# A change to a kernel

A Trainium2 kernel in raw Bass. Each change is traced through the code before it is run; then its result is given, and at the end why.

## The inputs

From the reference program:

~~~python
kernel_name = 'mk_flamingo_gated_d1_seqx_r8_52c833'
~~~

The reference program's inputs, by name, type and shape:

~~~text
x: float32 [64, 64, 256]
ctx_512: float32 [64, 64, 64]
g_xattn: float32 [1]
g_ffn: float32 [1]
L0_xattn_Wq: float32 [256, 256]
L0_xattn_Wkv_expand: float32 [512, 64]
L0_xattn_Wout: float32 [256, 256]
L0_ffn_W_up: float32 [1024, 256]
L0_ffn_b_up: float32 [1024]
L0_ffn_W_down: float32 [128, 1024]
L0_ffn_b_down: float32 [128]
L0_ffn_W_q: float32 [1024, 128]
L0_ffn_keys: float32 [8, 45, 2, 64]
L0_ffn_down_embed: float32 [2048, 128]
L0_ffn_up_embed: float32 [2048, 256]
~~~

## The kernel

This version passes the check below. Parts that the changes do not touch are left out, as marked.

~~~python
import concourse.bass as bass
from concourse import mybir
from contextlib import ExitStack
TOKENS, DM, CTX = 4096, 256, 64
SEQ, HEADS, HD = 64, 16, 16
DUP, DP = 1024, 128
RH, NK, K8 = 8, 45, 8
SLOTS = RH * K8
NE, R = 2048, 128
C = NE // R
TILE = 128
TILES = TOKENS // TILE
Q = TILE // 2
EPS = 1e-5
MASKED = -1e30
def flamingo_layer(nc, x, ctx_512, g_xattn, g_ffn, Wq, Wkv, Wout, W_up, b_up, W_down, b_down, W_r,
                   keys, down_embed, up_embed, out):
    F, H, U = mybir.dt.float32, mybir.dt.bfloat16, mybir.dt.uint32
# ... lines 19 to 24 left out
    with es:
        def sb(name, shape, dt=F):
# ... lines 27 to 29 left out
        ident = sb("ident", [128, 128])
# ... lines 31 to 34 left out
        a_iota = sb("a_iota", [128, K8, 2 * SLOTS], H)
        p_iota = sb("p_iota", [128, 1])
        minus_half = sb("minus_half", [128, 1])
        gates = sb("gates", [128, 2])
# ... lines 39 to 41 left out
        WkvT = sb("WkvT", [2 * CTX, 2 * DM])
        WoT = sb("WoT", [128, 2, DM])
        WupT = sb("WupT", [128, 2, DUP])
        WdT = sb("WdT", [128, DUP // 128, DP])
        simW = sb("simW", [DP, 2, RH * NK])
# ... lines 47 to 66 left out
        P = sb("P", [128, HEADS, SEQ])
        PT = sb("PT", [128, 8, TILE])
        up_act = sb("up_act", [128, 8, TILE])
# ... lines 70 to 75 left out
        xn2T = sb("xn2T", [128, 2, TILE])
        up_pre = P[:, :, :].rearrange("p h k -> p (h k)").rearrange("p (a t) -> p a t", a=8)
        up_t = up_act
# ... lines 79 to 86 left out
        top_rep = sb("top_rep", [128, K8, 2 * RH, K8], H)
        sums = sb("sums", [128, RH, K8, K8])
        best = sb("best", [128, RH, K8])
        besti = sb("besti", [128, RH, K8], U)
        ab_i = sb("ab_i", [128, 2, SLOTS], U)
        ab_h = sb("ab_h", [128, 2 * SLOTS], H)
        eq = sb("eq", [128, K8, 2 * SLOTS], H)
        xy = sb("xy", [128, 2, SLOTS])
        e_i = sb("e_i", [128, SLOTS], U)
        rc_i = sb("rc_i", [128, 2, SLOTS], U)
        r_h = sb("r_h", [128, SLOTS], H)
        sm_in = sb("sm_in", [128, 2, 2, SLOTS])
        dif = sb("dif", [128, RH, K8])
        ex = sb("ex", [128, RH, K8])
# ... lines 101 to 112 left out
        u_l = sb("u_l", [128, Q])
        u_ll = sb("u_ll", [128, Q])
# ... lines 115 to 125 stand in the diff
        wup_n = z_flat[0].rearrange("p (a k) -> p a k", a=8)
        wdn_n = z_flat[1][:, 0:DUP]
        wr_n = zl_flat[1][:, 0:1024].rearrange("p (h n) -> p h n", h=8)
        keys_n = zl_flat[1][:, 1024:2048].rearrange("p (h n) -> p h n", h=8)
# ... lines 130 to 136 stand in the diff
            "wo_pe x1_ok lstats lstats2 leps_ok lrstd_ok xn2_ok x2T_pe x2T_sb "
            "up_pe0 up_pe1 pre0 pre1 tanh0 tanh1 act0 act1 hid_pe hid_sb sim_pe0 sim_pe1 sim_sb0 sim_sb1 "
# ... lines 139 to 144 left out
        class Tile:
            def __init__(self, eng, t):
                self.eng, self.t, self.pair = eng, t, t // 2
            def wait(self, name):
                self.eng.wait_ge(S[name], self.t + 1)
            def wait_dma(self, name, n=1):
                self.eng.wait_ge(S[name], 16 * n * (self.t + 1))
            def wait_dma_side(self, name):
                self.eng.wait_ge(S[name], 16 * (self.pair + 1))
            def free(self, name, n=1):
                if self.t > 0:
                    self.eng.wait_ge(S[name], n * self.t)
# ... lines 157 to 159 left out
            def free_dma_side(self, name):
                if self.pair > 0:
                    self.eng.wait_ge(S[name], 16 * self.pair)
# ... lines 163 to 166 left out
        def start(eng, turn, i):
            one_turn(eng, turn, i)
# ... lines 169 to 174 left out
            return ap.bitcast(H)[:, :, 1::2]
# ... lines 176 to 183 stand in the diff
                    yield "wup_in", 1, [wup_n[:, 4 * g + o, k * 128:k * 128 + 128] for o in range(4)], \
                        WupT[:, k, 512 * g:512 * g + 512].rearrange("p (o m) -> p o m", o=4), 1.0
            for g in range(2):
                yield "wdn_in", 1, [wdn_n[:, 128 * (4 * g + o):128 * (4 * g + o) + 128] for o in range(4)], \
                    WdT[:, 4 * g:4 * g + 4, :], 0.5
            for g in range(4):
                yield "de_in", 1, [de_n[:, 4 * g + o, :] for o in range(4)], \
# ... lines 191 to 210 stand in the diff
            def turn(L, A, Fw, B, Ct, side):
                if L:
                    ls = 1 - side
                    L.free2("x1_ok")
                    sp.dma_start(xt[:, ls, :], x_d[L.t:L.t + 1, :, :].rearrange("a p d -> p (a d)")).then_inc(S[f"x_in{ls}"], 16)
                    L.free2("xT_pe")
                    sp.dma_start(ct[:, ls, :, :], ctx_d[L.t:L.t + 1, :, :].rearrange("a p d -> p a d").to_broadcast([128, 2, CTX])).then_inc(S[f"ctx_in{ls}"], 16)
                if B:
                    B.wait("rh_ok")
                    for half in range(2):
                        sp.dma_start(rows_d[side, :, half, :], r_h[half * Q:half * Q + Q, :]).then_inc(S["rows_out"], 16)
                    B.wait_dma("rows_out", 2)
# ... lines 223 to 231 left out
                    for part in range(2):
                        qs = slice(part * Q // 2, (part + 1) * Q // 2)
                        B.wait(f"hotrT{part}")
                        sp.dma_start_transpose(hot_r[:, qs, :], hot_rT[:, qs, :].rearrange("r q s -> r (q s)")).then_inc(S[f"hotr_in{part}"], 16)
                if Ct:
                    Ct.wait("y_ok")
                    sp.dma_start(out_d[Ct.t:Ct.t + 1, :, :].rearrange("a p d -> p (a d)"), x1k[:, 1 - side, :])\
                        .then_inc(S[f"y_out{1 - side}"], 16)
# ... lines 240 to 260 stand in the diff
                sp.wait_ge(S[f"y_out{side}"], 16 * (TILES // 2))
        @block.gpsimd
        def _(pool):
            def turn(L, A, Fw, B, Ct, side):
# ... lines 265 to 295 left out
            for s in range(2):
                rows = causal[s * SEQ:s * SEQ + SEQ, :, :]
                step(nc.gpsimd.affine_select(out=rows, in_=rows, compare_op=ALU.is_ge, fill=MASKED,
                                             base=0, pattern=[[0, 8], [-1, SEQ]], channel_multiplier=1))
            for s in range(2):
                rows = head_of[s * 64:s * 64 + 64, :]
                step(nc.gpsimd.affine_select(out=rows, in_=rows, compare_op=ALU.is_ge, fill=0.0,
                                             base=0, pattern=[[-HD, 4]], channel_multiplier=1))
                step(nc.gpsimd.affine_select(out=rows, in_=rows, compare_op=ALU.is_ge, fill=0.0,
# ... lines 305 to 316 stand in the diff
            def turn(L, A, Fw, B, Ct, side):
                def copy(dst, src, done, scale=1.0):
                    nc.scalar.activation(dst, src, ACT.Copy, scale=scale).then_inc(S[done], 1)
                def up_bias(n):
# ... lines 321 to 334 stand in the diff
                    A.wait("v_pe")
                    A.free("rT_pe")
# ... lines 337 to 339 left out
                    last.then_inc(S[f"v_sb{odd}"], 1)
                def similarities(s):
                    Fw.free2("top_i")
                    Fw.wait(f"sim_pe{s}")
# ... lines 344 to 350 stand in the diff
                        h = 8 * (n // 4) + 4 * half + n % 4
                        last = nc.scalar.activation(P[:, h, :], bS[half][:, SEQ * n:SEQ * n + SEQ], ACT.Exp, bias=smax[:, h:h + 1],
# ... lines 353 to 369 left out
                if A:
# ... lines 371 to 375 left out
                    copy(ctxT[:, :, :, :], bT[:, 256:384].rearrange("l (b k) -> l b k", b=2)
                         .unsqueeze(2).to_broadcast([2 * CTX, 2, 2, SEQ]), "ctxT_sb")
                if B:
# ... lines 379 to 388 stand in the diff
                if A:
                    A.wait("q_pe")
                    A.free("s_pe")
# ... lines 392 to 402 stand in the diff
                    values(0)
                    values(1)
                if B:
# ... lines 406 to 414 stand in the diff
                if Fw:
                    Fw.wait("hid_pe")
                    Fw.free("z_pe3")
                    nc.scalar.activation(hT[:, :], bD[:, 0:TILE], ACT.Identity, bias=bdn_sb[:, 0:1]).then_inc(S["hid_sb"], 1)
                if A:
                    probs_T(0)
                    probs_T(1)
# ... lines 422 to 427 stand in the diff
                if A:
# ... lines 429 to 434 stand in the diff
                    z_copy(2)
# ... lines 436 to 443 left out
                if B:
                    B.wait("sm_pe")
                    B.free2("hotc")
                    for half in range(2):
                        rows, cols = slice(half * 64, half * 64 + 64), slice(half * Q, half * Q + Q)
                        src = bT[rows, 256:512].rearrange("p (n t) -> p n t", n=2)
# ... lines 450 to 452 left out
                if A:
# ... lines 454 to 468 stand in the diff
            def turn(L, A, Fw, B, Ct, side):
                cs = 1 - side
                def gathered(k):
# ... lines 472 to 477 left out
                    for half in range(2):
                        rows = slice(64 * half, 64 * half + 64)
# ... lines 480 to 486 left out
                def hot_T(part):
                    qs = slice(part * Q // 2, (part + 1) * Q // 2)
                    B.wait_dma(f"rows_in{part}")
                    nc.vector.tensor_scalar(hot_rT[:, qs, :], hot_rT[:, qs, :], p_iota[:, 0:1], None, ALU.is_equal).then_inc(S[f"hotrT{part}"], 1)
                def coef_parts(n):
                    Ct.wait(f"uh{n + 1}")
                    Ct.free("w_pe3")
                    for half in range(2):
                        rows = slice(64 * half, 64 * half + 64)
# ... lines 496 to 499 left out
                def scores_max(half):
                    A.wait("s_pe")
                    nc.vector.reduce_max(smax[:, :].rearrange("p (a g h) -> p g a h", a=2, g=2)[:, half, :, :],
                                         bS[half][:, :].rearrange("p (a h k) -> p a h k", a=2, h=4), AX.X,
                                         negate=True).then_inc(S[f"max{half}"], 1)
# ... lines 505 to 562 stand in the diff
                    gathered(1)
# ... lines 564 to 566 left out
                    gathered_sum(2)
# ... lines 568 to 577 stand in the diff
                if Ct:
                    Ct.wait("u_ok")
                    nc.vector.tensor_copy(u_h[:, 0, :, :], u[:, :].unsqueeze(2).to_broadcast([128, Q, 2])).then_inc(S["uh1"], 1)
                    Ct.wait("uh1")
                    nc.vector.tensor_tensor(u_l[:, :], u[:, :], u_h[:, 0, :, 0], ALU.subtract).then_inc(S["ul_ok"], 1)
                    Ct.wait("ul_ok")
                    nc.vector.tensor_copy(u_h[:, 1, :, :], u_l[:, :].unsqueeze(2).to_broadcast([128, Q, 2])).then_inc(S["uh2"], 1)
                if Ct:
                    Ct.wait("uh2")
                    nc.vector.tensor_tensor(u_h[:, 2, :, :], u_l[:, :].unsqueeze(2).to_broadcast([128, Q, 2]), u_h[:, 1, :, :], ALU.subtract).then_inc(S["uh3"], 1)
# ... lines 588 to 590 left out
                if A:
# ... lines 592 to 597 stand in the diff
                        last = nc.vector.max(top[:, l, :], sims[:, 1 - side, l, :])
                    last.then_inc(S["top_v"], 1)
                if Fw:
                    Fw.wait("top_v")
                    nc.vector.tensor_tensor(sums[:, :, :, :],
                                            top[:, 0:RH, :].unsqueeze(3).to_broadcast([128, RH, K8, K8]),
                                            top[:, RH:2 * RH, :].unsqueeze(2).to_broadcast([128, RH, K8, K8]), ALU.add).then_inc(S["sums_ok"], 1)
                if B:
                    B.wait("ex_ok")
                    nc.vector.reduce_sum(exs[:, :, 0], ex[:, :, :], AX.X).then_inc(S["exs_ok"], 1)
                    B.wait("exs_ok")
                    nc.vector.reciprocal(exr[:, :, :], exs[:, :, :]).then_inc(S["exr_ok"], 1)
                if B:
                    B.wait("rci_ok")
                    B.free("sm_pe")
                    nc.vector.tensor_copy(sm_in[:, 0, :, :], rc_i[:, 1:2, :].to_broadcast([128, 2, SLOTS])).then_inc(S["rdup_ok"], 1)
                if B:
# ... lines 615 to 619 left out
                    last.then_inc(S["p_ok"], 1)
# ... lines 621 to 626 left out
                if L:
                    L.wait("stats2")
                    nc.vector.tensor_scalar(veps[:, :], mv[:, 1:2], EPS, None, ALU.add).then_inc(S["eps_ok"], 1)
                if B:
                    hot_T(0)
                    hot_T(1)
# ... lines 633 to 638 stand in the diff
                    A.wait("x1_ok")
                    nc.vector.bn_stats(st6b[:, :], x1[:, side, :]).then_inc(S["lstats"], 1)
                if A:
# ... lines 642 to 644 left out
                    nc.vector.tensor_scalar(vepsb[:, :], mvb[:, 1:2], EPS, None, ALU.add).then_inc(S["leps_ok"], 1)
                if L:
                    L.wait("rstd_ok")
                    L.free("xT_pe")
                    nc.vector.tensor_scalar(xn1[:, :], xt[:, 1 - side, :], mv[:, 0:1], rstd[:, 0:1], ALU.subtract, ALU.mult).then_inc(S["xn_ok"], 1)
# ... lines 650 to 654 left out
                if Fw:
# ... lines 656 to 658 left out
                    last.then_inc(S["best_v"], 1)
                if Fw:
                    Fw.wait("best_v")
                    for h in range(RH):
                        last = nc.vector.max_index(besti[:, h, :], best[:, h, :], sums[:, h, :, :].rearrange("p a b -> p (a b)"))
                    last.then_inc(S["best_i"], 1)
# ... lines 665 to 669 left out
                if Ct:
                    Ct.wait("out_pe")
                    Ct.wait("x1k_ok")
# ... lines 673 to 691 stand in the diff
                    if k % 2 == 0:
# ... lines 693 to 714 left out
                    last.then_inc(S[f"w_pe{k}"], 1)
# ... lines 716 to 725 stand in the diff
                    A.wait("q_sb")
# ... lines 727 to 734 stand in the diff
                        for g in range(2):
                            rows = slice(64 * g, 64 * g + 64)
# ... lines 737 to 740 left out
                def dense(n):
                    Fw.wait("hid_sb")
                    if n >= 2:
                        Fw.wait(f"z_sb{n - 2}")
                    elif A:
                        A.wait(f"exp{n}")
                    for m in range(4):
                        c = 4 * n + m
                        last = mm(bS[n % 2][:, 128 * m:128 * m + 128], deT[:, R * c:R * c + R], hT[:, :], start=True, stop=True)
                    last.then_inc(S[f"z_pe{n}"], 1)
# ... lines 751 to 768 left out
                if A:
# ... lines 770 to 772 left out
                        Ct.wait("sm_ok")
# ... lines 774 to 780 stand in the diff
                    A.wait("ctxT_sb")
                    A.free("x1_ok")
                    for m in range(2):
                        mm(bD[:, 256 + 128 * m:384 + 128 * m], WkvT[0:CTX, 128 * m:128 * m + 128], ctxT[0:CTX, :, 0, :], start=True, stop=True)
                    for m in range(2):
# ... lines 786 to 793 stand in the diff
                        rows = slice(CTX * s, CTX * s + CTX)
                        A.free(f"pt_sb{s}")
# ... lines 796 to 800 left out
                if Ct:
# ... lines 802 to 816 stand in the diff
                        last = mm(bD[:, 0:TILE], WdT[:, c, :], up_act[:, c, :], start=(c == 0), stop=(c == DUP // 128 - 1))
# ... lines 818 to 823 stand in the diff
                if A:
# ... lines 825 to 836 left out
                    for a in range(2):
# ... lines 838 to 846 stand in the diff
                    scatter(1)
                    scatter(2)
                if Ct:
# ... lines 850 to 858 stand in the diff
                    B.wait("rdup_ok")
                    B.wait("p_ok")
                    for n in range(2):
                        last = nc.tensor.transpose(bT[:, 256 + 128 * n:384 + 128 * n], sm_in[:, n, :, :].rearrange("p a s -> p (a s)"), ident[:, :])
# ... lines 863 to 904 stand in the diff
        "L0_ffn_up_embed"]
# ... lines 906 to 920 left out
~~~

## The check

Each version is built for the chip and then run in the instruction-level simulator with its race detector on. The run must end, and the outputs must be finite and agree with the reference within bounds. A version can fail by a data race, a semaphore race, a deadlock, NaN or inf, wrong values, a read of memory that it has not written, or a refusal by the build. The simulator fills memory that was never written with NaN and refuses most reads of bytes that still belong to an earlier tile.

## Change 1, to the kernel above

~~~diff
--- before.py
+++ after.py
@@ -115,11 +115,12 @@
         u_h = sb("u_h", [128, 3, Q, 2], H)
         uc = sb("uc", [128, 3, Q, 2 * C], H)
         coef = sb("coef", [R, C, 2, Q])
+        up_pre_fill = coef[:, :, :, :].rearrange("r c h q -> r (c h q)")[:, 0:DUP].rearrange("p (a t) -> p a t", a=8)
         banks = [es.enter_context(nc.psum_tensor(f"bank{i}", [128, 512], F)) for i in range(8)]
         bT, bD, bG0, bG1, bS0, bS1, bP0, bP1 = banks
         bG, bS, bP = (bG0, bG1), (bS0, bS1), (bP0, bP1)
         wq_n = P[:, 0:8, :].rearrange("p h k -> p (h k)").rearrange("p (a k) -> p a k", a=2)
-        wo_n = P[:, 8:16, :].rearrange("p h k -> p (h k)").rearrange("p (a k) -> p a k", a=2)
+        wo_n = up_act[:, 0:4, :].rearrange("p a t -> p (a t)").rearrange("p (a k) -> p a k", a=2)
         wkv_n = PT[:, 0:4, :].rearrange("p a (b k) -> p a b k", b=2)
         z_flat = [z[:, n, :, :].rearrange("p t c -> p (t c)") for n in range(2)]
         zl_flat = [zl[:, n, :, :].rearrange("p t c -> p (t c)") for n in range(2)]
@@ -130,7 +131,7 @@
         de_n = zl_flat[0].rearrange("p (c d) -> p c d", c=C)
         keysT = z_flat[1][:, 1024:2048].rearrange("p (h n) -> p h n", h=8)[:, :, 0:NK]
         S = {n: sem(n) for n in (
-            "wq_in wkvo_in wup_in wdn_in router_in de_in ue_in small_in "
+            "wq_in wkv_in wo_in wup_in wdn_in router_in de_in ue_in small_in "
             "const_step ident_ok consts gate_done wT_pe wT_dve wT_act simw_pe simw_done "
             "x_in0 x_in1 ctx_in0 ctx_in1 stats stats2 eps_ok rstd_ok xn_ok xT_pe xT_sb ctxT_sb q_pe v_pe q_sb v_sb0 v_sb1 "
             "kdiag s_pe max0 max1 exp0 exp1 pt_pe0 pt_pe1 pt_sb0 pt_sb1 av_pe rinv_ok rw_ok rT_pe rT_sb o_ok "
@@ -176,8 +177,9 @@
         def weight_groups():
             yield "wq_in", 1, [wq_n[:, o, k * 128:k * 128 + 128] for k in range(2) for o in range(2)], \
                 WqT[:, :, :].rearrange("p k (o m) -> p (k o) m", o=2), HD ** -0.5
-            yield "wkvo_in", 3, [wkv_n[:, o, :, :].rearrange("p b k -> p (b k)") for o in range(4)], WkvT[:, :].rearrange("p (o m) -> p o m", o=4), 1.0
-            yield "wkvo_in", 3, [wo_n[:, o, k * 128:k * 128 + 128] for k in range(2) for o in range(2)], \
+            yield "wkv_in", 2, [wkv_n[:, o, :, :].rearrange("p b k -> p (b k)") for o in range(4)], \
+                WkvT[:, :].rearrange("p (o m) -> p o m", o=4), 1.0
+            yield "wo_in", 1, [wo_n[:, o, k * 128:k * 128 + 128] for k in range(2) for o in range(2)], \
                 WoT[:, :, :].rearrange("p k (o m) -> p (k o) m", o=2), 1.0
             for k in range(2):
                 for g in range(2):
@@ -191,20 +193,22 @@
                     deT[:, 512 * g:512 * g + 512].rearrange("p (o m) -> p o m", o=4), 1.0
             for g in range(2):
                 yield "router_in", 3, [keys_n[0:NK, 4 * g + o, :] for o in range(4)], keysT[:, 4 * g:4 * g + 4, :], 1.0
-        ATTENTION, OTHERS = range(0, 3), range(3, len(list(weight_groups())))
-        def move_weights(eng, odd, numbers):
-            for n, (_, _, srcs, dst, scale) in enumerate(weight_groups()):
-                if n % 2 != odd or n not in numbers:
-                    continue
-                eng.wait_ge(S["wT_pe"], n + 1)
-                rows, w = srcs[0].shape[1], srcs[0].shape[0]
-                src = banks[n % 8][0:rows, :].rearrange("p (a w) -> p a w", w=128)[:, 0:len(srcs), 0:w]
-                if odd:
-                    nc.scalar.activation(dst, src, ACT.Copy, scale=scale).then_inc(S["wT_act"], 1)
-                elif scale == 1.0:
-                    nc.vector.tensor_copy(dst, src).then_inc(S["wT_dve"], 1)
-                else:
-                    nc.vector.tensor_scalar(dst, src, scale, None, ALU.mult).then_inc(S["wT_dve"], 1)
+        groups = list(weight_groups())
+        WQ, WKV, WO, WUP, WDN, DE, KEYS = 0, 1, 2, range(3, 7), range(7, 9), range(9, 13), range(13, 15)
+        BY_ACT = [WKV, *DE, *KEYS]
+        def weights_bank(n):
+            return bG[n % 2]
+        def copy_weights(eng, n):
+            _, _, srcs, dst, scale = groups[n]
+            eng.wait_ge(S["wT_pe"], n + 1)
+            rows, w = srcs[0].shape[1], srcs[0].shape[0]
+            src = weights_bank(n)[0:rows, :].rearrange("p (a w) -> p a w", w=128)[:, 0:len(srcs), 0:w]
+            if n in BY_ACT:
+                nc.scalar.activation(dst, src, ACT.Copy, scale=scale).then_inc(S["wT_act"], 1)
+            elif scale == 1.0:
+                nc.vector.tensor_copy(dst, src).then_inc(S["wT_dve"], 1)
+            else:
+                nc.vector.tensor_scalar(dst, src, scale, None, ALU.mult).then_inc(S["wT_dve"], 1)
         block = es.enter_context(nc.Block())
         @block.sync
         def _(sp):
@@ -240,21 +244,21 @@
             sp.dma_start(wq_n, Wq.rearrange("(a p) k -> p a k", p=128)).then_inc(S["wq_in"], 16)
             start(sp, turn, 0)
             for rows in range(2):
-                sp.dma_start(wkv_n[:, :, rows, :], Wkv.rearrange("(a p) k -> p a k", p=128)).then_inc(S["wkvo_in"], 16)
+                sp.dma_start(wkv_n[:, :, rows, :], Wkv.rearrange("(a p) k -> p a k", p=128)).then_inc(S["wkv_in"], 16)
+            sp.dma_start(wo_n, Wout.rearrange("(a p) k -> p a k", p=128)).then_inc(S["wo_in"], 16)
+            sp.dma_start(wup_n, W_up.rearrange("(a p) k -> p a k", p=128)).then_inc(S["wup_in"], 16)
+            start(sp, turn, 1)
+            sp.dma_start(gates[:, 0:1], g_xattn.rearrange("(a b) -> a b", b=1).to_broadcast([128, 1])).then_inc(S["small_in"], 16)
+            sp.dma_start(gates[:, 1:2], g_ffn.rearrange("(a b) -> a b", b=1).to_broadcast([128, 1])).then_inc(S["small_in"], 16)
             sp.dma_start(bup_sb[:, :], b_up.rearrange("(a p) -> p a", p=128), allow_slow_non_contiguous=True).then_inc(S["small_in"], 16)
             sp.dma_start(bdn_sb[:, :], b_down.rearrange("(p a) -> p a", a=1)).then_inc(S["small_in"], 16)
-            sp.dma_start(gates[:, 0:1], g_xattn.rearrange("(a b) -> a b", b=1).to_broadcast([128, 1])).then_inc(S["small_in"], 16)
-            sp.dma_start(gates[:, 1:2], g_ffn.rearrange("(a b) -> a b", b=1).to_broadcast([128, 1])).then_inc(S["small_in"], 16)
-            sp.dma_start(wo_n, Wout.rearrange("(a p) k -> p a k", p=128)).then_inc(S["wkvo_in"], 16)
-            start(sp, turn, 1)
+            sp.dma_start(wdn_n, W_down).then_inc(S["wdn_in"], 16)
+            sp.dma_start(de_n, down_embed.rearrange("(c r) d -> r c d", r=R)).then_inc(S["de_in"], 16)
             for s in range(2):
                 sp.dma_start(wr_n[s * 64:s * 64 + 64, :, :],
                              W_r[s * 512:s * 512 + 512, :].rearrange("(h n) p -> n h p", n=64)).then_inc(S["router_in"], 16)
-            sp.dma_start(wup_n, W_up.rearrange("(a p) k -> p a k", p=128)).then_inc(S["wup_in"], 16)
-            sp.dma_start(wdn_n, W_down).then_inc(S["wdn_in"], 16)
             sp.dma_start(keys_n[0:NK, :, :].rearrange("k h (s n) -> k h s n", s=2),
                          keys.rearrange("h k s n -> k h s n")).then_inc(S["router_in"], 16)
-            sp.dma_start(de_n, down_embed.rearrange("(c r) d -> r c d", r=R)).then_inc(S["de_in"], 16)
             sp.dma_start(ue[:, :, :], up_embed.rearrange("(c r) d -> r c d", r=R)).then_inc(S["ue_in"], 16)
             pipeline(sp, turn)
             for side in range(2):
@@ -305,12 +309,11 @@
                                              base=HD - 1, pattern=[[HD, 4]], channel_multiplier=-1))
             pool.wait_ge(S["ident_ok"], 1)
             nc.gpsimd.tensor_copy(ident_h[:, :], ident[:, :]).then_inc(S["consts"], 1)
-            start(pool, turn, 1)
             step(nc.gpsimd.memset(uc[:, :, :, :], 0.0))
             step(nc.gpsimd.iota(col_iota[:, :], pattern=[[1, C]], base=0, channel_multiplier=0, **small))
             step(nc.gpsimd.iota(a_iota[:, :, :], pattern=[[1, K8], [0, 2 * SLOTS]], base=0, channel_multiplier=0, **small))
             nc.gpsimd.iota(p_iota[:, :], pattern=[[0, 1]], base=0, channel_multiplier=1, **small).then_inc(S["consts"], 1)
-            pool.wait_ge(S["simw_done"], 1)
+            start(pool, turn, 1)
             pipeline(pool, turn)
         @block.scalar
         def _(act):
@@ -321,14 +324,16 @@
                     Fw.wait(f"up_pe{n}")
                     Fw.wait("pt_pe1")
                     Fw.free("hid_pe")
+                    pre, bank = (up_pre, bS[n]) if Ct else (up_pre_fill, bG[n])
                     for m in range(4):
                         c = 4 * n + m
-                        last = nc.scalar.activation(up_pre[:, c, :], bS[n][:, 128 * m:128 * m + 128], ACT.Identity,
+                        last = nc.scalar.activation(pre[:, c, :], bank[:, 128 * m:128 * m + 128], ACT.Identity,
                                                     bias=bup_sb[:, c:c + 1])
                     last.then_inc(S[f"pre{n}"], 1)
                 def up_tanh(n):
                     Fw.wait(f"pre{n}")
-                    nc.scalar.activation(up_t[:, 4 * n:4 * n + 4, :], up_pre[:, 4 * n:4 * n + 4, :], ACT.Tanh,
+                    pre = up_pre if Ct else up_pre_fill
+                    nc.scalar.activation(up_t[:, 4 * n:4 * n + 4, :], pre[:, 4 * n:4 * n + 4, :], ACT.Tanh,
                                          scale=0.5).then_inc(S[f"tanh{n}"], 1)
                 def values(odd):
                     rows = slice(odd * 64, odd * 64 + 64)
@@ -344,7 +349,7 @@
                     copy(sims[:, 1 - side, RH * s:RH * s + RH, :], bP[s][:, 0:RH * NK].rearrange("t (h k) -> t h k", h=RH), f"sim_sb{s}")
                 def exps(half):
                     A.wait(f"max{half}")
-                    if Fw:
+                    if Fw and Ct:
                         Fw.wait("act1")
                     A.free("rinv_ok")
                     for n in range(8):
@@ -379,10 +384,10 @@
                     B.wait("top_i")
                     B.free("pick_ok")
                     copy(top_rep[:, :, :, :], topi[:, :, :].rearrange("p l a -> p a l").unsqueeze(3).to_broadcast([128, K8, 2 * RH, K8]), "rep_ok")
-                if Fw:
+                if Fw and Ct:
                     up_bias(0)
                     up_tanh(0)
-                if B:
+                if B and Ct:
                     B.wait("dif_ok")
                     B.free("p_ok")
                     nc.scalar.activation(ex[:, :, :], dif[:, :, :], ACT.Exp).then_inc(S["ex_ok"], 1)
@@ -392,11 +397,16 @@
                     copy(qT[:, :, :], bD[:, 0:256].rearrange("p (a t) -> p a t", a=2), "q_sb")
                     A.wait("q_pe")
                     A.free("s_pe")
+                    if not Fw:
+                        act.wait_ge(S["consts"], 1)
                     for h in range(4):
                         last = nc.scalar.activation(k_diag[:, :, :, h, :], bD[:, 256:512].rearrange("p (a b k) -> p a b k", a=2, b=2),
                                                     ACT.Copy, scale=head_of[:, h:h + 1])
                     last.then_inc(S["kdiag"], 1)
-                if Fw:
+                if Fw and not Ct:
+                    up_bias(0)
+                    up_tanh(0)
+                if Fw and Ct:
                     up_bias(1)
                     up_tanh(1)
                 if A:
@@ -406,9 +416,22 @@
                     B.wait("x1_ok")
                     B.free_dma_side(f"y_out{side}")
                     copy(x1k[:, side, :], x1[:, side, :], "x1k_ok")
+                if A and not Fw:
+                    act.wait_ge(S["small_in"], 64)
+                    nc.scalar.activation(gates[:, :], gates[:, :], ACT.Tanh).then_inc(S["gate_done"], 1)
+                    act.wait_ge(S["gate_done"], 1)
+                    nc.scalar.activation(gates[:, 1:2], gates[:, 1:2], ACT.Copy, scale=0.5).then_inc(S["gate_done"], 1)
                 if A:
                     exps(0)
+                if Fw and not Ct:
+                    up_bias(1)
+                    up_tanh(1)
+                if A:
                     exps(1)
+                if B and not Ct:
+                    B.wait("dif_ok")
+                    B.free("p_ok")
+                    nc.scalar.activation(ex[:, :, :], dif[:, :, :], ACT.Exp).then_inc(S["ex_ok"], 1)
                 if Ct:
                     Ct.wait("zp_ok")
                     nc.scalar.activation(zt[:, :], zp[:, :], ACT.Tanh, scale=0.5).then_inc(S["zt_ok"], 1)
@@ -422,6 +445,9 @@
                     A.wait("rinv_ok")
                     A.free("rT_pe")
                     copy(r_wide[:, :, :], rinv[:, :].unsqueeze(2).to_broadcast([128, HEADS, HD]), "rw_ok")
+                if Fw and Fw.t == 0:
+                    for n in KEYS:
+                        copy_weights(act, n)
                 if Fw:
                     z_copy(0)
                     z_copy(1)
@@ -429,6 +455,9 @@
                     A.wait("rT_pe")
                     A.free("o_ok")
                     copy(rT[:, :, :], bD[:, 256:512].rearrange("d (a q) -> d a q", a=2), "rT_sb")
+                if A and not Fw:
+                    for n in DE:
+                        copy_weights(act, n)
                 if Fw:
                     similarities(0)
                     similarities(1)
@@ -454,15 +483,9 @@
                     A.wait("x2T_pe")
                     A.free("up_pe1")
                     copy(xn2T[:, :, :], bG1[:, 0:256].rearrange("p (a t) -> p a t", a=2), "x2T_sb")
-            act.wait_ge(S["small_in"], 64)
-            nc.scalar.activation(gates[:, :], gates[:, :], ACT.Tanh).then_inc(S["gate_done"], 1)
-            act.wait_ge(S["gate_done"], 1)
-            nc.scalar.activation(gates[:, 1:2], gates[:, 1:2], ACT.Copy, scale=0.5).then_inc(S["gate_done"], 1)
             start(act, turn, 0)
-            move_weights(act, 1, ATTENTION)
+            copy_weights(act, WKV)
             start(act, turn, 1)
-            move_weights(act, 1, OTHERS)
-            act.wait_ge(S["simw_done"], 1)
             pipeline(act, turn)
         @block.vector
         def _(dve):
@@ -505,58 +528,64 @@
                 def up_silu(n):
                     Fw.wait(f"tanh{n}")
                     nc.vector.scalar_tensor_tensor(up_act[:, 4 * n:4 * n + 4, :], up_t[:, 4 * n:4 * n + 4, :], 1.0,
-                                                   up_pre[:, 4 * n:4 * n + 4, :], ALU.add, ALU.mult).then_inc(S[f"act{n}"], 1)
+                                                   (up_pre if Ct else up_pre_fill)[:, 4 * n:4 * n + 4, :], ALU.add, ALU.mult).then_inc(S[f"act{n}"], 1)
+                def decode(T):
+                    T.wait("best_v")
+                    T.free("ex_ok")
+                    nc.vector.tensor_tensor(dif[:, :, :], best[:, :, :], best[:, :, 0:1].to_broadcast([128, RH, K8]),
+                                            ALU.subtract).then_inc(S["dif_ok"], 1)
+                    T.wait("best_i")
+                    nc.vector.tensor_scalar(ab_i[:, 0, :], besti[:, :, :].rearrange("p h k -> p (h k)"), 3, None,
+                                            ALU.logical_shift_right)
+                    nc.vector.tensor_scalar(ab_i[:, 1, :], besti[:, :, :].rearrange("p h k -> p (h k)"), 7, None,
+                                            ALU.bitwise_and).then_inc(S["b_ok"], 1)
+                    T.wait("b_ok")
+                    nc.vector.tensor_copy(ab_h[:, :], ab_i[:, :, :].rearrange("p a s -> p (a s)")).then_inc(S["ab_ok"], 1)
+                    T.wait("ab_ok")
+                    nc.vector.tensor_tensor(eq[:, :, :], ab_h[:, :].unsqueeze(1).to_broadcast([128, K8, 2 * SLOTS]),
+                                            a_iota[:, :, :], ALU.is_equal).then_inc(S["eq_ok"], 1)
+                    T.wait("eq_ok")
+                    T.wait("rep_ok")
+                    nc.vector.tensor_tensor(eq[:, :, :], eq[:, :, :], top_rep[:, :, :, :].rearrange("p a l k -> p a (l k)"),
+                                            ALU.mult).then_inc(S["pick_ok"], 1)
+                    T.wait("pick_ok")
+                    nc.vector.tensor_tensor(eq[:, 0:4, :], eq[:, 0:4, :], eq[:, 4:8, :], ALU.add).then_inc(S["tree4"], 1)
+                    T.wait("tree4")
+                    nc.vector.tensor_tensor(eq[:, 0:2, :], eq[:, 0:2, :], eq[:, 2:4, :], ALU.add).then_inc(S["tree2"], 1)
+                    T.wait("tree2")
+                    nc.vector.tensor_tensor(xy[:, :, :].rearrange("p a s -> p (a s)"), eq[:, 0, :], eq[:, 1, :], ALU.add).then_inc(S["xy_ok"], 1)
+                    T.wait("xy_ok")
+                    nc.vector.scalar_tensor_tensor(e_i[:, :], xy[:, 0, :], float(NK), xy[:, 1, :], ALU.mult, ALU.add).then_inc(S["e_ok"], 1)
+                    T.wait("e_ok")
+                    nc.vector.tensor_scalar(rc_i[:, 0, :], e_i[:, :], R - 1, None, ALU.bitwise_and)
+                    nc.vector.tensor_scalar(rc_i[:, 1, :], e_i[:, :], R.bit_length() - 1, None,
+                                            ALU.logical_shift_right).then_inc(S["rci_ok"], 1)
+                    T.wait("rci_ok")
+                    T.free("rows_out", 32)
+                    nc.vector.tensor_copy(r_h[:, :], rc_i[:, 0, :]).then_inc(S["rh_ok"], 1)
                 if Ct:
                     Ct.wait("sm_ok")
                     nc.vector.tensor_tensor(
                         hot_c[:, :, :].rearrange("s q (c b) -> s q c b", b=2),
                         c_sm[:, cs, :, :].unsqueeze(2).to_broadcast([128, Q, C // 2, 2]),
                         col_iota[:, :].rearrange("s (c b) -> s c b", b=2).unsqueeze(1).to_broadcast([128, Q, C // 2, 2]), ALU.is_equal).then_inc(S["hotc"], 1)
-                if B:
-                    B.wait("best_v")
-                    B.free("ex_ok")
-                    nc.vector.tensor_tensor(dif[:, :, :], best[:, :, :], best[:, :, 0:1].to_broadcast([128, RH, K8]),
-                                            ALU.subtract).then_inc(S["dif_ok"], 1)
-                if B:
-                    B.wait("best_i")
-                    nc.vector.tensor_scalar(ab_i[:, 0, :], besti[:, :, :].rearrange("p h k -> p (h k)"), 3, None,
-                                            ALU.logical_shift_right)
-                    nc.vector.tensor_scalar(ab_i[:, 1, :], besti[:, :, :].rearrange("p h k -> p (h k)"), 7, None,
-                                            ALU.bitwise_and).then_inc(S["b_ok"], 1)
-                    B.wait("b_ok")
-                    nc.vector.tensor_copy(ab_h[:, :], ab_i[:, :, :].rearrange("p a s -> p (a s)")).then_inc(S["ab_ok"], 1)
-                if B:
-                    B.wait("ab_ok")
-                    nc.vector.tensor_tensor(eq[:, :, :], ab_h[:, :].unsqueeze(1).to_broadcast([128, K8, 2 * SLOTS]),
-                                            a_iota[:, :, :], ALU.is_equal).then_inc(S["eq_ok"], 1)
-                    B.wait("eq_ok")
-                    B.wait("rep_ok")
-                    nc.vector.tensor_tensor(eq[:, :, :], eq[:, :, :], top_rep[:, :, :, :].rearrange("p a l k -> p a (l k)"),
-                                            ALU.mult).then_inc(S["pick_ok"], 1)
-                if B:
-                    B.wait("pick_ok")
-                    nc.vector.tensor_tensor(eq[:, 0:4, :], eq[:, 0:4, :], eq[:, 4:8, :], ALU.add).then_inc(S["tree4"], 1)
-                if B:
-                    B.wait("tree4")
-                    nc.vector.tensor_tensor(eq[:, 0:2, :], eq[:, 0:2, :], eq[:, 2:4, :], ALU.add).then_inc(S["tree2"], 1)
-                    B.wait("tree2")
-                    nc.vector.tensor_tensor(xy[:, :, :].rearrange("p a s -> p (a s)"), eq[:, 0, :], eq[:, 1, :], ALU.add).then_inc(S["xy_ok"], 1)
-                    B.wait("xy_ok")
-                    nc.vector.scalar_tensor_tensor(e_i[:, :], xy[:, 0, :], float(NK), xy[:, 1, :], ALU.mult, ALU.add).then_inc(S["e_ok"], 1)
-                    B.wait("e_ok")
-                    nc.vector.tensor_scalar(rc_i[:, 0, :], e_i[:, :], R - 1, None, ALU.bitwise_and)
-                    nc.vector.tensor_scalar(rc_i[:, 1, :], e_i[:, :], R.bit_length() - 1, None,
-                                            ALU.logical_shift_right).then_inc(S["rci_ok"], 1)
-                    B.wait("rci_ok")
-                    B.free("rows_out", 32)
-                    nc.vector.tensor_copy(r_h[:, :], rc_i[:, 0, :]).then_inc(S["rh_ok"], 1)
-                if Fw:
+                if B and Ct:
+                    decode(B)
+                if Fw and not Ct:
+                    up_silu(0)
+                    if A:
+                        scores_max(0)
+                        scores_max(1)
+                    up_silu(1)
+                if B and not Ct:
+                    decode(B)
+                if Fw and Ct:
                     up_silu(0)
                     up_silu(1)
                 if Ct:
                     gathered(0)
                     gathered_sum(0)
-                if A:
+                if A and (Ct or not Fw):
                     scores_max(0)
                     scores_max(1)
                 if Ct:
@@ -568,10 +597,15 @@
                     gathered_sum(3)
                     Ct.wait("zs3")
                     nc.vector.tensor_tensor(zp[:, :], zs[:, :], p_sm[:, cs, :], ALU.mult).then_inc(S["zp_ok"], 1)
+                if A and not Fw:
+                    for n in (WO, *WUP):
+                        copy_weights(dve, n)
                 if A:
                     A.wait("exp1")
                     A.free("rw_ok")
                     nc.vector.reciprocal(rinv[:, :], rsum[:, :]).then_inc(S["rinv_ok"], 1)
+                if A and not Fw:
+                    copy_weights(dve, WDN[0])
                 if Ct:
                     Ct.wait("zt_ok")
                     nc.vector.scalar_tensor_tensor(u[:, :], zt[:, :], 1.0, zp[:, :], ALU.add, ALU.mult).then_inc(S["u_ok"], 1)
@@ -592,6 +626,13 @@
                     A.wait("rT_sb")
                     A.free("wo_pe")
                     nc.vector.tensor_tensor(oT[:, :, :], bD[:, 0:256].rearrange("d (a q) -> d a q", a=2), rT[:, :, :], ALU.mult).then_inc(S["o_ok"], 1)
+                if A and not Fw:
+                    copy_weights(dve, WDN[1])
+                if Fw and Fw.t == 0:
+                    dve.wait_ge(S["simw_pe"], 1)
+                    for s in range(2):
+                        last = nc.vector.tensor_copy(simW[:, s, :], bG[s][:, 0:RH * NK])
+                    last.then_inc(S["simw_done"], 1)
                 if Fw:
                     Fw.wait("sim_sb1")
                     for l in range(2 * RH):
@@ -633,6 +674,8 @@
                 if A:
                     A.wait("wo_pe")
                     A.free2("x1k_ok")
+                    if not Fw:
+                        dve.wait_ge(S["gate_done"], 2)
                     nc.vector.scalar_tensor_tensor(x1[:, side, :], bD[:, 0:DM], gates[:, 0:1], xt[:, side, :],
                                                    ALU.mult, ALU.add).then_inc(S["x1_ok"], 1)
                 if A:
@@ -673,19 +716,31 @@
                     nc.vector.scalar_tensor_tensor(x1k[:, cs, :], bG0[:, 0:DM], gates[:, 1:2], x1k[:, cs, :],
                                                    ALU.mult, ALU.add).then_inc(S["y_ok"], 1)
             start(dve, turn, 0)
-            move_weights(dve, 0, ATTENTION)
-            dve.wait_ge(S["gate_done"], 2)
+            copy_weights(dve, WQ)
             start(dve, turn, 1)
-            move_weights(dve, 0, OTHERS)
-            dve.wait_ge(S["simw_pe"], 1)
-            for s in range(2):
-                last = nc.vector.tensor_copy(simW[:, s, :], banks[s][:, 0:RH * NK])
-            last.then_inc(S["simw_done"], 1)
             dve.wait_ge(S["consts"], 2)
             pipeline(dve, turn)
         @block.tensor
         def _(pe):
             mm = nc.tensor.matmul
+            def transpose_weights(n):
+                arrived, transfers, srcs, dst, scale = groups[n]
+                pe.wait_ge(S[arrived], 16 * transfers)
+                if n - 2 in BY_ACT:
+                    pe.wait_ge(S["wT_act"], BY_ACT.index(n - 2) + 1)
+                elif n >= 2:
+                    pe.wait_ge(S["wT_dve"], n - 1 - sum(a < n - 2 for a in BY_ACT))
+                for j, s in enumerate(srcs):
+                    rows = s.shape[0]
+                    last = nc.tensor.transpose(weights_bank(n)[0:s.shape[1], 128 * j:128 * j + rows], s, ident[0:rows, 0:rows])
+                last.then_inc(S["wT_pe"], 1)
+            def keys_by_queries():
+                pe.wait_ge(S["wT_act"], 7)
+                for h in range(RH):
+                    for s in range(2):
+                        rows = slice(64 * s, 64 * s + 64)
+                        last = mm(bG[s][:, NK * h:NK * h + NK], wr_n[rows, h, :], keysT[rows, h, :], start=True, stop=True)
+                last.then_inc(S["simw_pe"], 1)
             def turn(L, A, Fw, B, Ct, side):
                 cs = 1 - side
                 def gather(k):
@@ -716,10 +771,13 @@
                 def up(n):
                     Fw.wait("x2T_sb")
                     Fw.free(f"z_sb{2 + n}")
+                    if Fw.t == 0:
+                        pe.wait_ge(S["wT_dve"], 6)
+                    bank = bS[n] if Ct else bG[n]
                     for m in range(4):
                         c = 4 * n + m
                         for k in range(2):
-                            last = mm(bS[n][:, 128 * m:128 * m + 128], WupT[:, k, 128 * c:128 * c + 128], xn2T[:, k, :],
+                            last = mm(bank[:, 128 * m:128 * m + 128], WupT[:, k, 128 * c:128 * c + 128], xn2T[:, k, :],
                                       start=(k == 0), stop=(k == 1))
                     last.then_inc(S[f"up_pe{n}"], 1)
                 def scores():
@@ -727,8 +785,12 @@
                     A.wait("kdiag")
                     for g in range(2):
                         rows = slice(64 * g, 64 * g + 64)
-                        if Fw:
+                        if Fw and Ct:
                             Fw.wait(f"pre{g}")
+                        elif Fw:
+                            Fw.free(f"z_sb{2 + g}")
+                        else:
+                            pe.wait_ge(S["consts"], 1)
                         for s in range(2):
                             mm(bS[g][64 * s:64 * s + 64, :], ident_h[rows, rows], causal[rows, :, :].rearrange("p h k -> p (h k)"), start=True, stop=False)
                     for half in range(2):
@@ -774,7 +836,7 @@
                     for k in range(2):
                         nc.tensor.transpose(bT[:, 128 * k:128 * k + 128], xn1[:, 128 * k:128 * k + 128], ident[:, :])
                     nc.tensor.transpose(bT[:, 256:384], ct[:, side, :, :].rearrange("p b d -> p (b d)"), ident[:, :]).then_inc(S["xT_pe"], 1)
-                if Fw:
+                if Fw and Ct:
                     up(0)
                 if A:
                     A.wait("xT_sb")
@@ -786,8 +848,10 @@
                         for k in range(2):
                             last = mm(bD[:, 128 * m:128 * m + 128], WqT[:, k, 128 * m:128 * m + 128], xnT[:, k, :], start=(k == 0), stop=(k == 1))
                     last.then_inc(S["q_pe"], 1)
-                if Fw:
+                if Fw and Ct:
                     up(1)
+                if Fw and not Ct:
+                    up(0)
                 if A:
                     A.wait("ctxT_sb")
                     for s in range(2):
@@ -802,15 +866,26 @@
                     gather(0)
                 if A:
                     scores()
+                if Fw and not Ct:
+                    up(1)
+                if A and not Fw:
+                    transpose_weights(WO)
+                    for n in WUP[:2]:
+                        transpose_weights(n)
                 if Ct:
                     gather(1)
                     gather(2)
                     gather(3)
                 if A:
                     probs_T(0)
+                if A and not Fw:
+                    for n in WUP[2:]:
+                        transpose_weights(n)
                 if Fw:
                     if A:
                         A.wait("q_sb")
+                    if Fw.t == 0:
+                        pe.wait_ge(S["wT_dve"], 8)
                     for c in range(DUP // 128):
                         if c % 4 == 0:
                             Fw.wait(f"act{c // 4}")
@@ -818,6 +893,12 @@
                     last.then_inc(S["hid_pe"], 1)
                 if A:
                     probs_T(1)
+                if A and not Fw:
+                    transpose_weights(WDN[0])
+                if Fw and Fw.t == 0:
+                    pe.wait_ge(S["wT_act"], 5)
+                    for n in KEYS:
+                        transpose_weights(n)
                 if Fw:
                     dense(0)
                     dense(1)
@@ -838,9 +919,16 @@
                         last = mm(bD[:, 256 + 128 * a:384 + 128 * a], r_wide[:, 8 * a:8 * a + 8, :].rearrange("q h d -> q (h d)"), ident[:, :],
                                   start=True, stop=True)
                     last.then_inc(S["rT_pe"], 1)
+                if A and not Fw:
+                    transpose_weights(WDN[1])
+                if Fw and Fw.t == 0:
+                    keys_by_queries()
+                    dense(2)
+                    pe.wait_ge(S["simw_done"], 1)
                 if Fw:
                     similarity(0)
                     similarity(1)
+                if Fw and Fw.t > 0:
                     dense(2)
                 if Ct:
                     scatter(0)
@@ -850,9 +938,14 @@
                     scatter(3)
                 if A:
                     A.wait("o_ok")
+                    if not Fw:
+                        pe.wait_ge(S["wT_dve"], 2)
                     for k in range(2):
                         last = mm(bD[:, 0:DM], oT[:, k, :], WoT[:, k, :], start=(k == 0), stop=(k == 1))
                     last.then_inc(S["wo_pe"], 1)
+                if A and not Fw:
+                    for n in DE:
+                        transpose_weights(n)
                 if Fw:
                     dense(3)
                 if B:
@@ -863,42 +956,24 @@
                     last.then_inc(S["sm_pe"], 1)
                 if Ct:
                     Ct.wait("w_sb3")
+                    if Ct.t == 0:
+                        pe.wait_ge(S["ue_in"], 16)
                     for c in range(C):
                         last = mm(bG0[:, 0:DM], coef[:, c, :, :].rearrange("r h q -> r (h q)"), ue[:, c, :], start=(c == 0), stop=(c == C - 1))
                     last.then_inc(S["out_pe"], 1)
                 if A:
                     A.wait("xn2_ok")
+                    if not Fw:
+                        pe.wait_ge(S["wT_act"], 5)
                     for k in range(2):
                         last = nc.tensor.transpose(bG1[:, 128 * k:128 * k + 128], xn[:, 128 * k:128 * k + 128], ident[:, :])
                     last.then_inc(S["x2T_pe"], 1)
-            groups = list(weight_groups())
-            def transpose_weights(numbers):
-                for n in numbers:
-                    arrived, transfers, srcs, dst, scale = groups[n]
-                    pe.wait_ge(S[arrived], 16 * transfers)
-                    if n >= 8:
-                        pe.wait_ge(S["wT_act" if n % 2 else "wT_dve"], (n - 8) // 2 + 1)
-                    for j, s in enumerate(srcs):
-                        rows = s.shape[0]
-                        last = nc.tensor.transpose(banks[n % 8][0:s.shape[1], 128 * j:128 * j + rows], s, ident[0:rows, 0:rows])
-                    last.then_inc(S["wT_pe"], 1)
             pe.wait_ge(S["ident_ok"], 1)
-            transpose_weights(ATTENTION)
-            pe.wait_ge(S["wT_dve"], 2)
+            transpose_weights(WQ)
+            transpose_weights(WKV)
+            pe.wait_ge(S["wT_dve"], 1)
             pe.wait_ge(S["wT_act"], 1)
-            pe.wait_ge(S["consts"], 1)
             start(pe, turn, 1)
-            pe.wait_ge(S["x2T_sb"], 1)
-            transpose_weights(OTHERS)
-            pe.wait_ge(S["wT_dve"], (len(groups) + 1) // 2)
-            pe.wait_ge(S["wT_act"], len(groups) // 2)
-            for s in range(2):
-                rows = slice(64 * s, 64 * s + 64)
-                for h in range(RH):
-                    last = mm(banks[s][:, NK * h:NK * h + NK], wr_n[rows, h, :], keysT[rows, h, :], start=True, stop=True)
-            last.then_inc(S["simw_pe"], 1)
-            pe.wait_ge(S["simw_done"], 1)
-            pe.wait_ge(S["ue_in"], 16)
             pipeline(pe, turn)
 _INS = ["x", "ctx_512", "g_xattn", "g_ffn", "L0_xattn_Wq", "L0_xattn_Wkv_expand", "L0_xattn_Wout", "L0_ffn_W_up",
         "L0_ffn_b_up", "L0_ffn_W_down", "L0_ffn_b_down", "L0_ffn_W_q", "L0_ffn_keys", "L0_ffn_down_embed",
~~~

### Trace

1. The diff, in order.
- `up_pre_fill` views columns 0:1024 of `coef`. `wo_n` moves from `P[:, 8:16]` to `up_act[:, 0:4]`.
- `wkvo_in` becomes `wkv_in` and `wo_in`.
- `move_weights` becomes `copy_weights`, with banks `bG[n % 2]` and the list `BY_ACT`.
- sp reorders its loads. pool moves `start(pool, turn, 1)` and drops a `simw_done` wait.
- act: fill turns use `up_pre_fill` and `bG`; gates, DE and KEYS copies go inside turns; `exps` and `ex` are reordered.
- dve: `decode`, fill order, WO/WUP/WDN and `simW` copies inside turns.
- pe: transposes, `keys_by_queries` and waits inside turns; `up`, `scores` and `dense(2)` are reordered.

2. Turn roles. Turn 0 is L only; turn 1 has A.t=0 and no Fw; turn 2 has Fw.t=0; turn 3 adds B.t=0; turn 4 adds Ct. So `A and not Fw` is turn 1, and `Fw and not Ct` is turns 2 and 3. In the drain, Fw always has Ct beside it, so the old paths serve there.

3. Shapes. `coef` holds 16*2*64 = 2048 fp32 per partition, so 0:1024 fits as 8 by 128. `up_act[:, 0:4]` holds 512 columns, the 2 by 256 that Wout needs. No tensor is added and one semaphore is.

4. Do the transpose counts match? BY_ACT is [1, 9, 10, 11, 12, 13, 14]; dve copies 0, 2, 3, 4, 5, 6, 7, 8. For n=2, wT_dve >= 1 (WQ). n=3: wT_act >= 1 (WKV). n=4: 3-1 = 2 (WO). n=7: 6-1 = 5 (group 5). n=8: 6 (group 6). n=10: 9-1 = 8 (group 8). n=11: wT_act >= 2 (group 9). n=14: wT_act >= 5 (group 12). Each names the last reader of the bank. pe issues n ascending, so `wT_pe >= n + 1` is exact.

5. Turn 1, can it deadlock? pe: q, v, scores, 2, 3, 4, `probs_T(0)`, 5, 6, `probs_T(1)`, 7, `rT`, 8, wo, 9..12, x2T. dve: both maxima, copies 2..6, reciprocal, copy 7, `oT`, copy 8, x1. Copies of 5 and 6 need pe past `probs_T(0)`, hence exp0, which needs max0 (already issued) and small_in 64. All four small loads are issued by sp without a compute wait. Group 8 is transposed before pe waits on `o_ok`, and group 10 waits for copy 8, which follows `oT`. act copies 9..12 only after rT, and pe reaches them after wo. No cycle.

6. Are weights ready? `wo` waits wT_dve >= 2 (WQ, WO). `up` waits 6, which is WQ, WO and four WUP. The hidden matmul waits 8. x2T waits wT_act >= 5, covering all DE copies before any `dense`. `keys_by_queries` waits 7 = 1+4+2. `similarity` follows `simw_done`. The first `ue` use waits `ue_in`.

7. Constants. `scores` in turn 1 waits consts 1 for `ident_h` and `causal`, and act waits it for `head_of`. dve still waits consts 2 before turn 2. The gates have `gate_done` 1 between the two act instructions and 2 before dve reads. `small_in` 64 also covers the biases.

8. Staging overwritten too early? WQ lies in `P[:, 0:8]`; `exps` writes P after `max`, after pe transposed WQ. WKV in PT is transposed before turn 1. WO in `up_act` is first overwritten by `up_tanh(0)` in turn 2, behind `up_pe0`, which pe posts after transposing WO. PE completes matmuls in program order, as the Trainium skill's TensorE page states.

9. Does turn 2's `z_copy` destroy keysT before `keys_by_queries`? keysT is in `z_flat[1]`, and wr/keys are in `zl_flat[1]`; `dense(0)` and `dense(1)` precede the keys product. The lines giving the z slot are left out. If Fw.t=0 uses slot 0, the bytes written are those of WUP, already transposed in turn 1. Slot 1 is next written in turn 3, behind pe's keys product. No printed line shows a clash; this remains the main uncertainty. The dropped pool wait raises the same slot question for `zl`.

10. bG in turn 2. x2T in bG1 is copied before `up` (wait `x2T_sb`). up(0) fills bG0, up(1) bG1. Does KEYS (13 in bG1, 14 in bG0) collide with act reading them in `up_bias`? The hidden matmul waited act0 and act1, each after tanh and pre. The product rewrites both banks after wT_act 7; its alternating row halves go to different banks, so the row-tile rule on the PSUM page is met. dve reads them, and pe waits `simw_done` before the next x2T. dense(2) meanwhile writes bS0 only, after z_sb0.

11. Turn 2 order. act: kdiag, bias/tanh 0, values, exps(0), bias/tanh 1, exps(1). dve: silu 0, max 0, max 1, silu 1. pe: up(0) after q, scores, up(1). exps(0) needs max0, which needs silu 0 and s_pe, neither waiting on up(1). act KEYS copies wait for pe's transposes after `probs_T(1)`, whose exp1 is already issued. dve reaches `simw_pe` after `oT`, and rT precedes the keys product. No cycle.

12. Turn 3. `up_bias` waits `free("hid_pe")`, so `up_pre_fill`, `up_act` and both bG banks are past their turn 2 readers. Scores wait z_sb2 and z_sb3 for bS. `ex` moves after exps(1) and waits `dif_ok`; `decode` runs after silu 1, and `rep_ok` comes from earlier in act's turn, so it closes.

13. Turn 4 switchover. `up_pre` is P again: `up_bias` waits pt_pe1 >= 3, tile 2's transposes in turn 3, and `exps` waits act1 again. `coef` is first written for Ct after products that follow pe's turn 3 act1 wait, so dve's last read of `up_pre_fill` is ordered. Gathers on bG follow the same wait.

14. Weighing. Counts, banks and cross-engine orders all close on printed lines. The riskiest new access is KEYS in the bG banks beside the fill `up_bias`, closed by `Fw.wait(f"act{c // 4}")`. The residual doubt is the unseen z slot. The forecast is a pass.

Verdict before the run: it passes the check (chance of passing: 85 in 100).

### Result

The version passed the check. It also gave the right result on a Trainium2 chip.

## Why change 1 passed

A near version failed with a data race:

~~~text
RaceCondition: Single-core race (core 0)
WRITE(P) without proper synchronization with prior op READ(P) which is PE instruction #32, but this WRITE is only synchronized with PE instructions through #31.
Prior Instruction I-11113 :  PE Matmult wait:S[wT_dve]>=1 out=[dt.float32@bank2_set:[[512, 128], [1, 128]]] in=[dt.float32@ident_set:[[128, 128], [1, 128]], dt.float32@P_set+512:[[1024, 128], [1, 128]]] start_tensor_calc=True stop_tensor_calc=True is_transpose=True tile_size=(128, 128) tile_position=(0, 0) 
[cut]
~~~

From that version to this one:

~~~diff
--- before.py
+++ after.py
@@ -121,5 +121,5 @@
         bG, bS, bP = (bG0, bG1), (bS0, bS1), (bP0, bP1)
         wq_n = P[:, 0:8, :].rearrange("p h k -> p (h k)").rearrange("p (a k) -> p a k", a=2)
-        wo_n = P[:, 8:16, :].rearrange("p h k -> p (h k)").rearrange("p (a k) -> p a k", a=2)
+        wo_n = up_act[:, 0:4, :].rearrange("p a t -> p (a t)").rearrange("p (a k) -> p a k", a=2)
         wkv_n = PT[:, 0:4, :].rearrange("p a (b k) -> p a b k", b=2)
         z_flat = [z[:, n, :, :].rearrange("p t c -> p (t c)") for n in range(2)]
@@ -198,5 +198,5 @@
         BY_ACT = [WKV, *DE, *KEYS]
         def weights_bank(n):
-            return bG0 if n in KEYS else bG[n % 2]
+            return bG[n % 2]
         def copy_weights(eng, n):
             _, _, srcs, dst, scale = groups[n]
@@ -446,10 +446,10 @@
                     A.free("rT_pe")
                     copy(r_wide[:, :, :], rinv[:, :].unsqueeze(2).to_broadcast([128, HEADS, HD]), "rw_ok")
-                if Fw:
-                    z_copy(0)
-                    z_copy(1)
                 if Fw and Fw.t == 0:
                     for n in KEYS:
                         copy_weights(act, n)
+                if Fw:
+                    z_copy(0)
+                    z_copy(1)
                 if A:
                     A.wait("rT_pe")
@@ -727,7 +727,5 @@
                 arrived, transfers, srcs, dst, scale = groups[n]
                 pe.wait_ge(S[arrived], 16 * transfers)
-                if n == KEYS[1]:
-                    pe.wait_ge(S["wT_act"], 6)
-                elif n - 2 in BY_ACT:
+                if n - 2 in BY_ACT:
                     pe.wait_ge(S["wT_act"], BY_ACT.index(n - 2) + 1)
                 elif n >= 2:
~~~

The easiest place to break is the staging of Wout. This change moves `transpose_weights(WO)` into turn 1, after `scores()`. `exps` waits for `max0` or `max1`, which follow `s_pe`, so nothing makes it wait for that transpose. In the old kernel WO was in `ATTENTION`, transposed before `start(pe, turn, 1)`, so the chain `s_pe`, max, `exps` covered a `wo_n` in `P[:, 8:16]`.

The line that holds is `wo_n = up_act[:, 0:4, :]...`. The first compute write there is `up_tanh(0)` in turn 2. It waits `pre0`, which follows `up_pe0`. PE posts that after the WO transposes, and `up` also waits `wT_dve` >= 6.

The near version kept `wo_n` in P. Its message names a PE transpose reading `P_set+512` (8 heads of 64) into bank2, which is `bG0`, with `S[wT_dve]>=1`. That is group 2, WO: wait 2-1 = 1, bank `bG[0]`. The write reaches only PE #31, and the read is #32. The writer is not named; likely it is an `exps` activation into `P[:, h, :]`.

The deciding rule is the checker's, as the message states it: a write must be ordered after the prior PE read.

The trace in hindsight. The forecast was right. Step 8 decided it: WO in `up_act`, overwritten only behind `up_pe0`. The counts in step 4 recount correctly, but its sentence that each wait names the last reader of the bank is false for n=14. Between group 12's copy and group 14, `up_bias(0)` reads bG0 in turn 2, and what covers that read is the `act0` wait named in step 10.

Step 12 is false where `free("hid_pe")` is said to put "both bG banks" past "their turn 2 readers": `hid_pe` is posted before the KEYS transposes and before the `simW` copies from bG. What orders those is PE's own `pe.wait_ge(S["simw_done"], 1)` before turn 3.

Step 14 ranked KEYS as riskiest, while the near run failed on WO. Its claim that the orders all close on printed lines is also false. The turn roles in step 2, the z slot in step 9, `free2` behind step 5 and the `coef` writer in step 13 rested on left-out lines. The passes, in the simulator and on the chip, showed no fault from them; the slot itself stays unprinted.

To carry over. When a weight transpose is moved from the preamble into a pipelined turn, find the first compute write to its staging buffer and check that this write waits on something PE posts after the transpose.
